# A change to a kernel

A Trainium2 kernel in raw Bass. Each change is traced through the code before it is run; then its result is given, and at the end why.

## The inputs

From the reference program:

~~~python
kernel_name = 'mk_decoder_preln_d2_seqx_r4_6996e3'
~~~

The reference program's inputs, by name, type and shape:

~~~text
x: float32 [32, 128, 256]
ctx_1024: float32 [32, 128, 256]
fside_BxS2_0: float32 [32, 128]
L0_attn_Wq: float32 [256, 256]
L0_attn_bq: float32 [256]
L0_attn_Wk: float32 [256, 256]
L0_attn_bk: float32 [256]
L0_attn_Wv: float32 [256, 256]
L0_attn_bv: float32 [256]
L0_attn_Wo: float32 [256, 256]
L0_attn_bo: float32 [256]
L0_attn_scale: float32 [1]
L0_xattn_Wq_w: float32 [256, 256]
L0_xattn_Wq_b: float32 [256]
L0_xattn_Wk_w: float32 [256, 256]
L0_xattn_Wk_b: float32 [256]
L0_xattn_Wv_w: float32 [256, 256]
L0_xattn_Wv_b: float32 [256]
L0_ffn_router_w: float32 [256, 8]
L0_ffn_router_b: float32 [8]
L0_ffn_expert_w: float32 [8, 256, 256]
L0_ffn_expert_b: float32 [8, 256]
L1_attn_W_qkv: float32 [256, 768]
L1_attn_W_out: float32 [256, 256]
L1_xattn_Wq: float32 [256, 256]
L1_xattn_Wkv: float32 [256, 512]
L1_xattn_Wo: float32 [256, 256]
L1_xattn_q_norm_w: float32 [16]
L1_xattn_k_norm_w: float32 [16]
L1_ffn_clip_x: float32 [1]
L1_ffn_clip_down: float32 [1]
L1_ffn_w_gate: float32 [704, 256]
L1_ffn_w_up: float32 [704, 256]
L1_ffn_w_down: float32 [256, 704]
~~~

## The kernel

This version passes the check below. Parts that the changes do not touch are left out, as marked.

~~~python
import numpy as np
import concourse.bass as bass
from concourse import mybir
from contextlib import ExitStack
F32 = mybir.dt.float32
BF16 = mybir.dt.bfloat16
F32R = mybir.dt.float32r
U32 = mybir.dt.uint32
I32 = mybir.dt.int32
ALU = mybir.AluOpType
ACT = mybir.ActivationFunctionType
AX = mybir.AxisListType
B, S, D = 32, 128, 256
P = 128
KC = D // P
H, HD = 16, 16
# ... lines 17 to 31 left out
ROW_BUFS = 8
# ... lines 33 to 35 left out
def waits(eng, sem, value):
    if isinstance(value, int) and value <= 0:
        return
    eng.wait_ge(sem, value)
# ... lines 40 to 58 left out
def seq(x, b):
    if isinstance(b, int):
        return x[:, b, :]
    return x[:, bass.ds(b, 1), :].rearrange("p a d -> p (a d)")
# ... lines 63 to 66 left out
class Norm:
    def __init__(self, ctx, nc, name, sem):
        self.stats = ctx.enter_context(nc.sbuf_tensor(f"{name}_stats", [P, 2, 6], F32))
        self.mean_var = ctx.enter_context(nc.sbuf_tensor(f"{name}_mean_var", [P, 2, 2], F32))
        self.var_eps = ctx.enter_context(nc.sbuf_tensor(f"{name}_var_eps", [P, 2, 1], F32))
        self.rstd = ctx.enter_context(nc.sbuf_tensor(f"{name}_rstd", [P, 2, 1], F32))
        self.mean_done = sem("mean_done")
        self.eps_added = sem("eps_added")
        self.rstd_done = sem("rstd_done")
def norm_statistics(dve, n, k, x, b, par, waited=False):
    if not waited:
        waits(dve, n.rstd_done, b - 1)
    dve.bn_stats(n.stats[:, par, :], seq(x, b))
    dve.drain()
    dve.bn_aggr(n.mean_var[:, par, :], n.stats[:, par, :]).then_inc(n.mean_done, 1)
def norm_rstd(pool, n, k, b, par):
    pool.wait_ge(n.mean_done, b + 1)
    pool.tensor_tensor(n.var_eps[:, par, :], n.mean_var[:, par, 1:2], k.eps[:, 0:1], ALU.add).then_inc(n.eps_added, 1)
    pool.wait_ge(n.eps_added, b + 1)
    pool.tensor_tensor(n.rstd[:, par, :], n.var_eps[:, par, :], k.minus_half[:, 0:1],
                       ALU.pow).then_inc(n.rstd_done, 1)
def heads_attention(nc, name, x, k, w_in, w_out, qkv_bias=None, out_bias=None, mask=None, mask_from=(0, 0),
                    keep=None, mask_by_dve=False, rope=None, batch_rope=None, ctx_t=None, scale=1.0,
                    loads=(), x_arrives={}, pool_after=None, fold=None, fill=None,
                    gathered=None, fetch=None):
    XN, PR, QK, SC, PV = 1, 2, 3, 4, 5
    with ExitStack() as ctx:
        sems, held = [], ExitStack()
        def sb(n, shape, dt=F32):
            return ctx.enter_context(nc.sbuf_tensor(f"{name}_{n}", shape, dt))
        def bank(n):
            return ctx.enter_context(nc.psum_tensor(f"{name}_{n}", [P, 512], F32))
        def sem(n):
            sems.append(held.enter_context(nc.semaphore(f"{name}_{n}")))
            return sems[-1]
        split = isinstance(w_in, tuple)
        rotated = rope is not None or batch_rope is not None
        late = batch_rope is not None
# ... lines 105 to 110 stand in the diff
        if x_split:
            xn_low = sb("xn_low", [P, 2, KC, S], F32R)
            xn_low_done = sem("xn_low_done")
        if ctx_t is not None:
# ... lines 115 to 120 left out
        if rotated:
            qk = sb("qk", [P, 2 * D])
            by_cos = sb("by_cos", [P, 2 * D])
            by_sin = sb("by_sin", [P, 2 * D])
            qk_rot = sb("qk_rot", [P, 2 * D])
        if late:
            squares = sb("squares", [P, 2 * D])
# ... lines 128 to 135 stand in the diff
            row_added = sem("row_added")
        q_t = sb("q_t", [P, 2, KC, S])
        k_t = sb("k_t", [P, 2, 2, KC, S])
        v = sb("v", [P, 4, H, 2 * HD])
# ... lines 140 to 144 left out
        share = sb("share", [P, H])
# ... lines 146 to 152 left out
        vm_bank, qk_bank, turn_bank, o_bank = map(bank, ("vm_bank", "qk_bank", "turn_bank", "o_bank"))
        v_p, neg_max_p = vm_bank[:, 0:D], vm_bank[:, D:D + S]
        xn_tp = (vm_bank if late else turn_bank)[:, 0:D]
        o_tp, out_p = o_bank[:, 0:D], o_bank[:, D:2 * D]
        o_rows = o_bank[:].rearrange("p (h d) -> p h d", d=2 * HD)
        (v_ready, xn_done, xn_tp_done, xn_t_done, qk_p_done, v_p_done, v_done, qk_done, cos_done,
         sin_done, rot_done, qkt_p_done, qk_t_done, scores_done, max_done, high_done, parts_done,
         max_p_done, max_t_done, shifted, exp_done, zeroed, pv_done, o_wide_done, o_rows_done,
         share_done, o_n_done, o_tp_done, o_t_done, out_p_done, x_biased, x_done) = map(sem, (
             "v_ready", "xn_done", "xn_tp_done", "xn_t_done", "qk_p_done", "v_p_done", "v_done",
# ... lines 163 to 168 left out
        def upto(n):
            return min(n, B) if isinstance(n, int) else n
        if ctx_t is None:
            @block.sync
            def _(sp):
                clear_former(sp, k)
                if fetch is not None:
                    fetch(sp)
                if fill is not None:
# ... lines 178 to 183 left out
        else:
            @block.sync
            def _(sp):
                def load(b, par):
                    waits(sp, c_low_done if split else v_p_done, b - 1)
                    src = ctx_t[b] if isinstance(b, int) else \
                        ctx_t[bass.ds(b, 1)].rearrange("a d t -> (a d) t")
# ... lines 191 to 199 left out
        def _(pe):
            for s, n in loads:
                pe.wait_ge(s, n)
            def turn_x(b, par):
                pe.wait_ge(xn_done, b + 1)
                if late:
# ... lines 206 to 215 left out
                last.then_inc(xn_tp_done, 1)
            def project_qk(b, par):
                pe.wait_ge(xn_t_done, b + 1)
                waits(pe, qk_t_done if not rotated else squared if late else qk_done, b)
# ... lines 220 to 325 left out
            def weighted_values(b, vbuf):
                pe.wait_ge(exp_done if mask is None else zeroed, 4 * b + 4)
# ... lines 328 to 372 left out
            def body(t, phase, live):
                if live(SC):
                    scores(t - SC, (phase - SC) % 2)
                if live(PV):
                    weighted_values(t - PV, (phase - PV) % 4)
                if live(XN):
                    turn_x(t - XN, (phase - XN) % 2)
                if live(PR):
                    project_qk(t - PR, (phase - PR) % 2)
                if live(PV):
                    turn_o(t - PV)
                if live(QK) and late:
                    turn_qk(t - QK)
                if live(SC):
                    turn_max(t - SC)
                    scores_turned(t - SC, (phase - SC) % 2)
# ... lines 389 to 391 left out
                if live(PR):
                    project_v(t - PR, (phase - PR) % 2)
                if live(PV):
                    project_out(t - PV)
                if live(PR) and rotated and not late:
                    turn_qk(t - PR)
                if fold is not None and isinstance(t, int) and t == B + 2:
# ... lines 399 to 401 left out
        def _(dve):
# ... lines 403 to 415 left out
            def max_parts(b):
# ... lines 417 to 420 left out
                dve.tensor_tensor(neg_max_parts[:, :, 4:8], neg_max[:],
                                  neg_max_parts[:, :, 0:4].bitcast(F32), ALU.subtract
# ... lines 423 to 428 left out
            def by_cosines(b, tab):
                dve.wait_ge(qk_done, b + 1)
                waits(dve, rot_done, b)
                cos = tab[:, 0:2 * HD].rearrange("p (a d) -> p a d", a=2)
                dve.tensor_tensor(by_cos[:].rearrange("p (a h d) -> p a h d", a=2, h=H),
# ... lines 434 to 439 stand in the diff
                    dve.memset(neg_max_parts[:].bitcast(F32), 0.0)
# ... lines 441 to 467 stand in the diff
                if live(QK) and late:
                    b = t - QK
                    dve.wait_ge(rms_done, b + 1)
                    dve.wait_ge(turned, b + 1)
                    waits(dve, qkt_p_done, b)
                    dve.tensor_tensor(qk_rot[:].rearrange("p (h d) -> p h d", d=HD),
                                      by_cos[:].rearrange("p (h d) -> p h d", d=HD),
                                      rms[:, :, None].broadcast_to([P, 2 * H, HD]),
                                      ALU.mult).then_inc(rot_done, 1)
# ... lines 477 to 479 left out
                if live(PR) and rotated and not late:
                    b = t - PR
# ... lines 482 to 485 left out
                if live(PR) and late:
                    b = t - PR
                    dve.wait_ge(squared, b + 1)
                    waits(dve, rms_done, b)
# ... lines 490 to 492 left out
                    dve.tensor_tensor(mean_sq[:], sum_sq[:], k.rms_eps[:], ALU.add).then_inc(rms_eps, 1)
                if live(PV):
                    b = t - PV
                    dve.wait_ge(o_rows_done, b + 1)
                    dve.reciprocal(share[:], o_rows[:, :, HD]).then_inc(share_done, 1)
                    dve.wait_ge(share_done, b + 1)
                    waits(dve, o_tp_done, b)
# ... lines 500 to 505 stand in the diff
                    by_cosines(t - PR, seq(batch_rope, t - PR))
                if live(XN) and x_split:
                    b = t - XN
                    dve.wait_ge(xn_t_done, b + 1)
                    waits(dve, v_p_done, b - 1)
                    dve.tensor_tensor(xn_low[:, xp, :, :].rearrange("p c t -> p (c t)"), xn_tp,
                                      xn_t[:, xp, :, :].rearrange("p c t -> p (c t)").bitcast(F32),
                                      ALU.subtract).then_inc(xn_low_done, 1)
                if live(XN) and split and late:
                    b = t - XN
                    dve.wait_ge(c_high_done, b + 1)
                    waits(dve, v_p_done, b - 1)
                    dve.tensor_tensor(c_low[:, xp, :, :].rearrange("p c t -> p (c t)"),
                                      c_t[:, xp, :, :].rearrange("p c t -> p (c t)"),
                                      c_high[:, xp, :, :].rearrange("p c t -> p (c t)").bitcast(F32),
                                      ALU.subtract).then_inc(c_low_done, 1)
                if live(PV) and turn_by_dve:
# ... lines 523 to 526 left out
                if live(PR) and rotated:
                    b = t - PR
                    dve.wait_ge(sin_done, b + 1)
                    dve.wait_ge(cos_done, b + 1)
                    if not late:
                        waits(dve, qkt_p_done, b)
# ... lines 533 to 538 stand in the diff
                    waits(dve, pv_done, 4 * b - 12)
                    if isinstance(t, int) and t == PR:
                        dve.wait_ge(v_ready, 2)
                    dve.tensor_tensor(v[:, (phase - PR) % 4, :, 0:HD],
# ... lines 543 to 545 left out
                if live(SC) and keep is not None:
                    zero_hidden(t - SC, 0)
                    zero_hidden(t - SC, 1)
                if live(PV):
                    b = t - PV
                    dve.wait_ge(out_p_done, b + 1)
                    if out_bias is not None:
                        dve.wait_ge(x_biased, b + 1)
                    dve.tensor_tensor(seq(x, b), out_p, seq(x, b), ALU.add).then_inc(x_done, 1)
                if live(SC) and keep is not None:
# ... lines 556 to 559 left out
        def _(act):
            def exps(b, g):
                act.wait_ge(shifted, 4 * b + g + 1)
                waits(act, pv_done, 4 * b)
                act.activation(probs_t[:, g, :, :].rearrange("p j s -> p (j s)"), score_banks[g][:],
                               ACT.Exp).then_inc(exp_done, 1)
            def copy_qk_t(b, par):
                src = turn_bank if rotated else qk_bank
                act.wait_ge(qkt_p_done if rotated else qk_p_done, b + 1)
                waits(act, shifted, 4 * b - 4)
                act.activation(q_t[:, par, :, :].rearrange("p c t -> p (c t)"), src[:, 0:2 * S],
                               ACT.Copy, scale=scale)
                for half, kept in enumerate((k.even_rows, k.odd_rows)):
                    last = act.activation(k_t[:, par, half, :, :].rearrange("p c t -> p (c t)"),
                                          src[:, 2 * S:4 * S], ACT.Copy, scale=kept[:, 0:1])
                last.then_inc(qk_t_done, 1)
            def body(t, phase, live):
                xp = (phase - XN) % 2
                if live(QK) and not late:
                    copy_qk_t(t - QK, (phase - QK) % 2)
                if live(XN) and ctx_t is not None and split:
                    b = t - XN
# ... lines 582 to 591 left out
                if live(XN):
                    b = t - XN
                    act.wait_ge(xn_tp_done, b + 1)
# ... lines 595 to 597 left out
                if live(PR) and late:
                    b = t - PR
# ... lines 600 to 604 left out
                    act.activation(squares[:], qk_bank[:], ACT.Square).then_inc(squared, 1)
                if live(SC):
# ... lines 607 to 609 left out
                    for j, kept in enumerate((k.even_parts, k.odd_parts)):
                        last = act.activation(neg_max_t[:, j, :], neg_max_p, ACT.Copy, scale=kept)
                    last.then_inc(max_t_done, 1)
                if live(QK) and late:
                    copy_qk_t(t - QK, (phase - QK) % 2)
                if live(SC):
                    exps(t - SC, 0)
                if live(PV) and not turn_by_dve:
                    b = t - PV
                    act.wait_ge(o_tp_done, b + 1)
                    waits(act, out_p_done, b)
                    act.activation(o_t[:].rearrange("p c t -> p (c t)"), o_tp,
                                   ACT.Copy).then_inc(o_t_done, 1)
# ... lines 623 to 628 stand in the diff
                        act.wait_ge(v_ready, 2)
                    act.wait_ge(v_p_done, b + 1)
                    waits(act, pv_done, 4 * b - 12)
                    act.activation(v[:, (phase - PR) % 4, :, 0:HD],
                                   v_p.rearrange("p (h d) -> p h d", d=HD), ACT.Copy).then_inc(v_done, 1)
                if fold is not None and isinstance(t, int) and t == B + 2:
                    act.wait_ge(fold.product_done, 1)
                    act.activation(fold.w_qk[:].rearrange("p c n -> p (c n)"), qk_bank[:], ACT.Copy)
# ... lines 637 to 642 stand in the diff
            def gather(b):
                waits(pool, row_added, b - 3)
                pool.indirect_dma_start(row_in[:, b % 4, :], None, rows_out,
# ... lines 646 to 655 stand in the diff
                    pool.tensor_tensor(seq(x, b), seq(x, b), out_bias[:], ALU.add
                                       ).then_inc(x_biased, 1)
                if live(PR) and rotated:
                    b = t - PR
                    pool.wait_ge(qk_done, b + 1)
                    waits(pool, turned if late else rot_done, b)
                    tab = rope if not late else seq(batch_rope, b)
                    sin = tab[:, 2 * HD:4 * HD].rearrange("p (a f d) -> p a f d", a=2, f=2)
                    dst = by_sin[:].rearrange("p (a h f d) -> p a h f d", a=2, h=H, f=2)
                    src = qk[:].rearrange("p (a h f d) -> p a h f d", a=2, h=H, f=2)
                    for f in range(2):
                        last = pool.tensor_tensor(dst[:, :, :, f, :], src[:, :, :, 1 - f, :],
                                                  sin[:, :, f, :][:, :, None, :].broadcast_to(
                                                      [P, 2, H, HD // 2]), ALU.mult)
                    last.then_inc(sin_done, 1)
                if live(SC) and by_position:
                    b = t - SC
                    for g in range(HG):
                        pool.wait_ge(exp_done, 4 * b + g + 1)
                        pool.tensor_tensor(arrived[:, g:g + 1], k.eps[:, 0:1], k.eps[:, 0:1], ALU.add)
                        pool.affine_select(probs_t[:, g, :, :], probs_t[:, g, :, :], [[0, 4], [1, S]],
                                           ALU.is_ge, 0.0, base=0, channel_multiplier=-1
# ... lines 678 to 694 stand in the diff
                pool_after(pool)
        blocks.close()
        hand_on(k, sems, held)
def context_attention(nc, name, x, k, w_qk, row_weights, columns, w_v, v_bias, ctx_t, loads,
                      pool_after=None):
    with ExitStack() as ctx:
        sems, held = [], ExitStack()
        def sb(n, shape, dt=F32):
            return ctx.enter_context(nc.sbuf_tensor(f"{name}_{n}", shape, dt))
        def bank(n):
            return ctx.enter_context(nc.psum_tensor(f"{name}_{n}", [P, 512], F32))
# ... lines 706 to 708 left out
        norm = Norm(ctx, nc, name, sem)
        by_weights = sb("by_weights", [P, D])
        row_sum = sb("row_sum", [P, 2, 1])
        xn = sb("xn", [P, 2, D])
# ... lines 713 to 723 left out
        xn_bank, q_bank, v_bank, score_bank, pt_bank, out_bank = map(
# ... lines 725 to 727 left out
        (xn_done, xn_tp_done, xn_t_done, q_p_done, row_sum_done, row_done, v_p_done, v_done, q_t_done,
         scores_done, max_done, shift_done, exp_done, share_done, pt_p_done, pt_done, out_p_done,
         x_done) = map(
             sem, ("xn_done", "xn_tp_done", "xn_t_done", "q_p_done", "row_sum_done", "row_done",
# ... lines 732 to 736 left out
        def _(sp):
            def load(b, buf):
                waits(sp, scores_done, b - 3)
                src = ctx_t[b] if isinstance(b, int) else \
                    ctx_t[bass.ds(b, 1)].rearrange("a d t -> (a d) t")
                sp.dma_start(c_t[:, buf, :, :], src.rearrange("(c p) t -> p c t", p=P)
                             ).then_inc(c_loaded[buf], 16)
# ... lines 744 to 750 left out
        def _(pe):
            for s, n in loads:
                pe.wait_ge(s, n)
            def body(t, phase, live):
                par, other = phase % 2, 1 - phase % 2
                if live(1):
                    b = t - 1
                    pe.wait_ge(xn_done, b + 1)
                    waits(pe, xn_t_done, b)
                    for c in range(KC):
                        last = pe.transpose(xn_tp[:, c * S:(c + 1) * S],
                                            xn[:, other, c * P:(c + 1) * P], k.ident[:])
                    last.then_inc(xn_tp_done, 1)
# ... lines 764 to 777 left out
                if live(1):
# ... lines 779 to 787 left out
                    buf = (phase - 1) % 4
                    pe.wait_ge(c_loaded[buf], 4 * (b - buf) + 16)
# ... lines 790 to 803 left out
        def _(dve):
            norm_statistics(dve, norm, k, x, 0, 0)
            def body(t, phase, live):
# ... lines 807 to 818 left out
                if live(0):
                    dve.wait_ge(norm.rstd_done, t + 1)
                    waits(dve, xn_tp_done, t - 1)
                    dve.tensor_scalar(xn[:, par, :], seq(x, t), norm.mean_var[:, par, 0:1],
                                      norm.rstd[:, par, :], ALU.subtract, ALU.mult
                                      ).then_inc(xn_done, 1)
# ... lines 825 to 839 left out
                if live(0):
                    dve.wait_ge(xn_done, t + 1)
# ... lines 842 to 846 left out
                if live(2):
                    b = t - 2
                    dve.wait_ge(exp_done, b + 1)
                    dve.reciprocal(share[:, (phase - 2) % 4, :], total[:, par, :]).then_inc(share_done, 1)
# ... lines 851 to 856 left out
                if live(3):
# ... lines 858 to 860 left out
                    dve.scalar_tensor_tensor(seq(x, b), out_bank[:, 0:D], share[:, (phase - 3) % 4, :],
                                             seq(x, b), ALU.mult, ALU.add).then_inc(x_done, 1)
            pipeline(dve, body, 4, 4)
        @block.scalar
        def _(act):
            def body(t, phase, live):
                par, other = phase % 2, 1 - phase % 2
                if live(1):
                    b = t - 1
                    act.wait_ge(xn_tp_done, b + 1)
# ... lines 871 to 881 left out
                if live(1):
# ... lines 883 to 885 left out
                    for f in range(KC):
                        last = act.activation(q_t[:, other, f, :], q_p[:, f * S:(f + 1) * S],
                                              ACT.Identity, bias=columns[:, f:f + 1],
                                              scale=D ** -0.5)
# ... lines 890 to 902 left out
def experts(nc, name, x, k, w_router, router_bias, w_experts, expert_bias, rows_in, rows_out,
            zero_filled, scattered, y_stored, slots, gates, loads, pool_after=None, act_first=None):
    with ExitStack() as ctx:
        sems, held = [], ExitStack()
        def sb(n, shape, dt=F32):
            return ctx.enter_context(nc.sbuf_tensor(f"{name}_{n}", shape, dt))
        def bank(n):
            return ctx.enter_context(nc.psum_tensor(f"{name}_{n}", [P, 512], F32))
# ... lines 911 to 914 left out
        mean_var = sb("mean_var", [P, 4, 2])
        var_eps = sb("var_eps", [P, 4, 1])
        rstd = sb("rstd", [P, 4, 1])
        xn = sb("xn", [P, ROW_BUFS, D])
# ... lines 919 to 928 left out
        before = sb("before", [P, 2, E], BF16)
# ... lines 930 to 954 left out
        (mean_done, eps_added, rstd_done, xn_done, xn_tp_done, xn_t_done, logits_p_done, logits_done,
# ... lines 956 to 958 left out
         out_done, y_done) = map(sem, (
# ... lines 960 to 982 left out
        def _(pe):
            for s, n in loads:
                pe.wait_ge(s, n)
            for t in periods:
                b = t - 1
                if 0 <= b < B:
                    pe.wait_ge(xn_done, b + 1)
# ... lines 990 to 993 left out
                    last.then_inc(xn_tp_done, 1)
# ... lines 995 to 1041 left out
        def _(dve):
            def statistics(b):
                waits(dve, rstd_done, (b - 4) // 2 + 1)
                dve.bn_stats(stats[:, b % 2, :], x[:, b, :])
            def mean_and_variance(b):
                dve.drain()
                dve.bn_aggr(mean_var[:, b % 4, :], stats[:, b % 2, :]).then_inc(mean_done, 1)
# ... lines 1049 to 1056 left out
            for t in periods:
# ... lines 1058 to 1062 left out
                if t < B:
                    dve.wait_ge(rstd_done, t // 2 + 1)
                    waits(dve, xn_tp_done, t - ROW_BUFS + 1)
                    if t >= ROW_BUFS:
                        dve.wait_ge(scattered[t % ROW_BUFS], 16 * (t // ROW_BUFS))
                    dve.tensor_scalar(xn[:, t % ROW_BUFS, :], x[:, t, :], mean_var[:, t % 4, 0:1],
                                      rstd[:, t % 4, :], ALU.subtract, ALU.mult
                                      ).then_inc(xn_done, 1)
# ... lines 1071 to 1086 left out
                if t + 3 < B:
                    waits(dve, xn_done, t)
# ... lines 1089 to 1139 left out
            dve.tensor_tensor(bias_parts[32:64, :], bias_rows[32:64, :],
                              bias_parts[32:64, :].bitcast(F32), ALU.subtract).then_inc(bias_done, 1)
# ... lines 1142 to 1150 left out
            for i in range(TILES + 1):
                if i < TILES:
                    dve.wait_ge(high_done, i + 1)
                    waits(dve, out_done, i - 1)
                    dve.tensor_tensor(xt_low[:, i % 2, :, :].rearrange("p c t -> p (c t)"),
                                      turn_banks[i % 2][:, 0:D],
                                      xt_high[:, i % 2, :, :].rearrange("p c t -> p (c t)").bitcast(F32),
                                      ALU.subtract).then_inc(low_done, 1)
# ... lines 1159 to 1161 left out
        def _(act):
            if act_first is not None:
                act_first(act)
            for b in range(B):
                act.wait_ge(xn_tp_done, b + 1)
# ... lines 1167 to 1172 left out
            act.activation(powers[:].rearrange("p b e -> p (b e)"),
                           logits[:].rearrange("p b e -> p (b e)"), ACT.Exp).then_inc(exp_done, 1)
# ... lines 1175 to 1188 left out
        def _(pool):
            def pair_rstd(j):
                pair = slice(2 * j % 4, 2 * j % 4 + 2)
                pool.wait_ge(mean_done, 2 * j + 2)
                waits(pool, xn_done, 2 * j - 2)
# ... lines 1194 to 1197 left out
                pool.tensor_tensor(rstd[:, pair, :], var_eps[:, pair, :],
                                   k.minus_half[:, 0:2, None], ALU.pow).then_inc(rstd_done, 1)
            pair_rstd(0)
            pool.wait_ge(zero_filled, 16 * FILLS)
            for t in periods:
# ... lines 1203 to 1205 left out
                if 0 <= b < B:
                    pool.wait_ge(slot_done, b + 1)
                    pool.indirect_dma_start(
                        rows_in, bass.IndirectOffsetOnAxis(ap=slots_in[:, b:b + 1], axis=0),
                        xn[:, b % ROW_BUFS, :], None).then_inc(scattered[b % ROW_BUFS], 16)
# ... lines 1211 to 1222 left out
def quantised_ffn(nc, name, x, k, w_gate, w_up, w_down, clips, out, loads):
    with ExitStack() as ctx:
        def sb(n, shape, dt=F32, c=ctx):
            return c.enter_context(nc.sbuf_tensor(f"{name}_{n}", shape, dt))
        def bank(n, c, dt=F32):
            return c.enter_context(nc.psum_tensor(f"{name}_{n}", [P, 2048 // (4 if dt == F32 else 2)], dt))
        def sem(n):
            return ctx.enter_context(nc.semaphore(f"{name}_{n}"))
# ... lines 1231 to 1261 left out
        with ExitStack() as part:
            norm = Norm(part, nc, name, sem)
# ... lines 1264 to 1268 left out
            scale = dict(gate=gate_scale, up=up_scale, down=down_scale)
# ... lines 1270 to 1317 left out
            def _(act):
                act.activation(exps[:], clips[:], ACT.Exp, scale=-1.0).then_inc(sig_exp, 1)
                for number, n in enumerate(names):
                    act.wait_ge(inverted, number + 1)
                    for c in range(shapes[n][1]):
                        last = act.activation(raw[n][:, c, :], raw[n][:, c, :], ACT.Copy, bias=ROUND,
                                              scale=inverse[n][:, c:c + 1])
# ... lines 1325 to 1348 left out
            def _(dve):
# ... lines 1350 to 1355 left out
                def body(t, par, live):
                    if live(0):
                        norm_statistics(dve, norm, k, x, t, par)
                    if live(1):
                        b = t - 1
                        dve.wait_ge(norm.rstd_done, b + 1)
                        dve.tensor_scalar(seq(flat, b), seq(x, b), norm.mean_var[:, 1 - par, 0:1],
                                          norm.rstd[:, 1 - par, :], ALU.subtract, ALU.mult
                                          ).then_inc(xn_done, 1)
                    if live(2):
                        b = t - 2
                        dve.wait_ge(xn_done, b + 1)
# ... lines 1368 to 1374 left out
                for number, n in enumerate(names):
# ... lines 1376 to 1380 left out
                    dve.reciprocal(inverse[n][:], scale[n][:]).then_inc(inverted, 1)
                for c in range(KC):
                    dve.tensor_scalar(diagonal[:, c, :], k.ident[:], down_scale[:, c:c + 1], None,
                                      ALU.mult).then_inc(diag_done, 1)
# ... lines 1385 to 1405 left out
        with ExitStack() as part:
# ... lines 1407 to 1451 left out
            def _(act):
                def body(t, par, live):
# ... lines 1454 to 1473 left out
                    if live(0):
                        act.activation(unit(xn_all, t), unit(xn_all, t), ACT.Copy, bias=ROUND,
                                       scale=act_inverse[:, 0:1]).then_inc(scaled, 1)
# ... lines 1477 to 1490 left out
            def _(dve):
                dve.memset(hidden_max[:], 0.0).then_inc(zeroed, 1)
                dve.wait_ge(zeroed, 1)
                def body(t, par, live):
# ... lines 1495 to 1499 left out
                    if live(3):
                        u = t - 3
                        for i in range(IC):
# ... lines 1503 to 1513 left out
                            dve.scalar_tensor_tensor(dst, up_banks[i % 3][0:r, :],
                                                     up_scale[0:r, i:i + 1], silu[0:r, i % 3, :],
                                                     ALU.mult, ALU.mult).then_inc(hidden_done, 1)
# ... lines 1517 to 1527 left out
                dve.tensor_scalar(act_scale[:, 1:2], max_bank[:, P:P + 1], sig[:, 1:2], 1.0 / QMAX,
                                  ALU.mult, ALU.mult).then_inc(sc, 1)
# ... lines 1530 to 1534 left out
        with ExitStack() as part:
# ... lines 1536 to 1538 left out
            h_scaled, h_clipped, h_ints_done, down_done, addend_done, x_done = map(sem, (
# ... lines 1540 to 1549 left out
            def _(dve):
                def body(t, par, live):
                    if live(0):
                        for r, lo, hi in parts:
                            h = hidden_part(t, r, lo, hi)
                            dve.tensor_scalar(h, h, act_inverse[0:r, 1:2], ROUND,
                                              ALU.mult, ALU.add).then_inc(h_scaled, 1)
# ... lines 1557 to 1562 left out
                    if live(1):
                        u = t - 1
                        for s in range(U):
# ... lines 1566 to 1568 left out
                            dve.tensor_tensor(addend[:, s, :], out_banks[s][:, 0:D], down_row[:],
                                              ALU.mult).then_inc(addend_done, 1)
# ... lines 1571 to 1596 left out
            def _(pool):
                def body(t, par, live):
                    for s in range(U):
                        n = U * t + s
                        pool.wait_ge(addend_done, n + 1)
                        pool.tensor_tensor(seq(x, n), seq(x, n), addend[:, s, :], ALU.add
# ... lines 1603 to 1616 left out
def decoder(nc, a, out):
    with ExitStack() as ctx:
        def sb(n, shape, dt=F32, c=ctx):
            return c.enter_context(nc.sbuf_tensor(n, shape, dt))
        def sem(n):
            return ctx.enter_context(nc.semaphore(n))
# ... lines 1623 to 1635 left out
            table[n] for n in ("ident", "even_rows", "odd_rows", "iota", "even_parts", "odd_parts"))
        k.earlier, k.region, k.region_start, k.upto, k.tile_no = (
            table[n] for n in ("earlier", "region", "region_start", "upto", "tile_no"))
        k.ident_bf = sb("ident_bf", [P, P], BF16)
# ... lines 1640 to 1645 stand in the diff
        x_loaded = [sem("x_loaded0"), sem("x_loaded1")]
        k.constants_done = sem("constants_done")
        with ExitStack() as early:
            def big(n, shape, dt=F32):
# ... lines 1650 to 1673 left out
            row_loaded = [sem(f"row_loaded{i}") for i in range(4)]
            slots = big("slots", [P, B], U32)
            gates = big("gates", [P, B])
            rows_in = nc.dram_tensor("rows_in", (ROWS, D), F32, kind="Internal").ap()
            rows_out = nc.dram_tensor("rows_out", (TILES * S, D), F32, kind="Internal").ap()
# ... lines 1679 to 1692 left out
            def halve(pool, n, chunks):
                pool.wait_ge(loaded[n][0], 16)
                for c in chunks:
                    pool.tensor_copy(high[n][:, c, :], weights[n][:, c, :]).then_inc(halved[n], 1)
                    pool.wait_ge(halved[n], 2 * c + 1)
                    pool.tensor_tensor(low[n][:, c, :], weights[n][:, c, :],
                                       high[n][:, c, :].bitcast(F32), ALU.subtract
# ... lines 1700 to 1709 left out
            def rope_angles(pool):
                sine, cosine, turns, part = (rope_parts[i] for i in (7, 3, 0, 1))
                step(pool, pool.tensor_tensor(sine, pos[:, :, None].broadcast_to([P, B, HD // 2]),
                                              table["freq"][:, None, :].broadcast_to([P, B, HD // 2]),
                                              ALU.mult))
                step(pool, pool.tensor_scalar(turns, sine, 1.0 / TWO_PI, ROUND, ALU.mult, ALU.add))
                step(pool, pool.tensor_scalar(turns, turns, -ROUND, None, ALU.add))
                for part_of in PI_PARTS:
                    step(pool, pool.tensor_scalar(part, turns, -part_of, None, ALU.mult))
# ... lines 1719 to 1721 left out
                step(pool, pool.tensor_scalar(turns, cosine, 1.0 / TWO_PI, ROUND, ALU.mult, ALU.add))
                step(pool, pool.tensor_scalar(turns, turns, -ROUND, -TWO_PI, ALU.add, ALU.mult))
# ... lines 1724 to 1729 left out
            def rope_table(pool):
                half = HD // 2
                pool.wait_ge(sines_done, 2)
                step(pool, pool.tensor_scalar(rope_parts[6], rope_parts[7], -1.0, None, ALU.mult))
                step(pool, pool.tensor_scalar(norm_w[:, 1, :], norm_w[:, 1, :], HD ** 0.5, None, ALU.mult))
                for to, source in ((0, 3), (1, 3), (2, 3), (3, 3), (4, 6), (5, 7), (6, 6), (7, 7)):
                    which, f = to % 4 // 2, (to if to < 4 else 1 - to) % 2
                    w = norm_w[:, which, f * half:(f + 1) * half]
                    step(pool, pool.tensor_tensor(rope_parts[to], rope_parts[source],
                                                  w[:, None, :].broadcast_to([P, B, half]), ALU.mult))
# ... lines 1740 to 1745 left out
            with ExitStack() as part:
                scale = sb("l0_scale", [P, 1], F32, part)
# ... lines 1748 to 1751 left out
                smalls = [(tables[:], a["tables"]), (scale[:], spread(a["L0_scale"], 1)),
# ... lines 1753 to 1778 left out
                        act.dma_start(dst, src).then_inc(small[i], 16)
                @block.vector
                def _(dve):
# ... lines 1782 to 1787 stand in the diff
                        dve.wait_ge(s, 16)
                    dve.tensor_copy(k.ident_bf[:], k.ident[:])
                    dve.tensor_copy(k.pick[:], table["pick"][:, :, None].broadcast_to([P, 2, S]))
                    dve.tensor_copy(causal[:], table["causal"].rearrange("p (a s) -> p a s", a=2))
                    dve.tensor_copy(window[:], table["window"].rearrange("p (a s) -> p a s", a=2))
                    for lo in (0, 2 * HD):
                        dve.tensor_scalar(l0_rope[:, lo:lo + HD], l0_rope[:, lo:lo + HD], scale[:],
                                          None, ALU.mult)
                    for s in small[2:] + row_loads:
                        dve.wait_ge(s, 16)
                    dve.tensor_tensor(fold.products[:], l0_xattn_bq[:], l0_xattn_bk[:], ALU.mult
# ... lines 1799 to 1815 left out
            experts(nc, "l0f", x, k, w["L0_router"], rows_of["L0_router_b"], (high["L0_experts"], low["L0_experts"]),
                    a["L0_expert_b"], rows_in, rows_out, zero_filled, scattered, y_stored, slots, gates,
                    [loaded["L0_router"], (halved["L0_experts"], 2 * KC)],
                    pool_after=lambda pool: halve(pool, "L1_xattn_w_in", range(KC)), act_first=rope_waves)
            heads_attention(nc, "l1a", x, k, w["L1_attn_w_in"], w["L1_attn_w_out"], mask=window, keep=table["keep"],
                            gathered=(rows_out, y_stored, row_loaded, slots, gates),
                            scale=HD ** -0.5, loads=[loaded["L1_attn_w_in"], loaded["L1_attn_w_out"]],
# ... lines 1823 to 1850 left out
def kernel(**inputs):
# ... lines 1852 to 1856 left out
    order = _np.arange(D).reshape(H, HD // 2, 2).transpose(0, 2, 1).reshape(D)
# ... lines 1858 to 1892 left out
~~~

## The check

Each version is built for the chip and then run in the instruction-level simulator with its race detector on. The run must end, and the outputs must be finite and agree with the reference within bounds. A version can fail by a data race, a semaphore race, a deadlock, NaN or inf, wrong values, a read of memory that it has not written, or a refusal by the build. The simulator fills memory that was never written with NaN and refuses most reads of bytes that still belong to an earlier tile.

## Change 1, to the kernel above

~~~diff
--- before.py
+++ after.py
@@ -105,6 +105,7 @@
         x_split = split and not late
         turn_by_dve = qkv_bias is None
         by_position = mask is not None and keep is None
+        ahead = turn_by_dve
         norm = Norm(ctx, nc, name, sem)
         xn = sb("xn", [P, 2, D])
         xn_t = sb("xn_t", [P, 2, KC, S], F32R if x_split else F32)
@@ -128,8 +129,13 @@
             sum_sq = sb("sum_sq", [P, 2 * H])
             mean_sq = sb("mean_sq", [P, 2 * H])
             rms = sb("rms", [P, 2 * H])
+            log_sq = sb("log_sq", [P, 2 * H])
+            root = sb("root", [P, 2 * H])
+            half_root_sq = sb("half_root_sq", [P, 2 * H])
             squared, summed, rms_eps, rms_done, turned = map(
                 sem, ("squared", "summed", "rms_eps", "rms_done", "turned"))
+            logged, rooted, root_squared, error_done, factor_done = map(
+                sem, ("logged", "rooted", "root_squared", "error_done", "factor_done"))
         if gathered is not None:
             rows_out, y_stored, row_loaded, slots, gates = gathered
             row_in = sb("row_in", [P, 4, D])
@@ -434,6 +440,29 @@
                                   qk[:].rearrange("p (a h d) -> p a h d", a=2, h=H),
                                   cos[:, :, None, :].broadcast_to([P, 2, H, HD]),
                                   ALU.mult).then_inc(cos_done, 1)
+            def add_row(b, buf):
+                dve.wait_ge(row_loaded[buf], 4 * (b - buf) + 16)
+                gate = gates[:, b:b + 1] if isinstance(b, int) else gates[:, bass.ds(b, 1)]
+                dve.scalar_tensor_tensor(seq(x, b), row_in[:, buf, :], gate, seq(x, b),
+                                         ALU.mult, ALU.add).then_inc(row_added, 1)
+            def next_norm(t, phase, live):
+                par = phase % 2
+                if live(-1) and gathered is not None:
+                    add_row(t + 1, (phase + 1) % 4)
+                    dve.wait_ge(row_added, t + 2)
+                if live(0):
+                    dve.wait_ge(norm.rstd_done, t + 1)
+                    waits(dve, xn_tp_done, t - 1)
+                    dve.tensor_scalar(xn[:, par, :], seq(x, t), norm.mean_var[:, par, 0:1],
+                                      norm.rstd[:, par, :], ALU.subtract, ALU.mult
+                                      ).then_inc(xn_done, 1)
+                if live(-1):
+                    norm_statistics(dve, norm, k, x, t + 1, 1 - par, waited=gathered is not None)
+            if gathered is not None:
+                add_row(0, 0)
+                dve.wait_ge(row_added, 1)
+            if ahead:
+                norm_statistics(dve, norm, k, x, 0, 0)
             def body(t, phase, live):
                 par, xp = phase % 2, (phase - XN) % 2
                 if isinstance(t, int) and t == 0:
@@ -441,27 +470,18 @@
                     dve.memset(v[:], 0.0).then_inc(v_ready, 1)
                     dve.wait_ge(v_ready, 1)
                     dve.memset(v[:, :, :, HD:HD + 1], 1.0).then_inc(v_ready, 1)
-                if live(0) and gathered is not None:
-                    buf = phase % 4
-                    dve.wait_ge(row_loaded[buf], 4 * (t - buf) + 16)
-                    gate = gates[:, t:t + 1] if isinstance(t, int) else gates[:, bass.ds(t, 1)]
-                    dve.scalar_tensor_tensor(seq(x, t), row_in[:, buf, :], gate, seq(x, t),
-                                             ALU.mult, ALU.add).then_inc(row_added, 1)
-                    dve.wait_ge(row_added, t + 1)
-                    waits(dve, xn_done, t - 1)
-                if live(XN):
+                if not ahead and live(XN):
                     b = t - XN
                     dve.wait_ge(norm.rstd_done, b + 1)
                     waits(dve, xn_tp_done, b - 1)
                     dve.tensor_scalar(xn[:, xp, :], seq(x, b), norm.mean_var[:, xp, 0:1],
                                       norm.rstd[:, xp, :], ALU.subtract, ALU.mult
                                       ).then_inc(xn_done, 1)
-                if live(0):
+                if not ahead and live(0):
                     if isinstance(t, int) and t in x_arrives:
                         dve.wait_ge(x_arrives[t], 16)
-                    if gathered is None:
-                        waits(dve, xn_done, t - 1)
-                    norm_statistics(dve, norm, k, x, t, par, waited=gathered is not None)
+                    waits(dve, xn_done, t - 1)
+                    norm_statistics(dve, norm, k, x, t, par)
                 if live(SC):
                     for g in range(HG - 1):
                         head_max(t - SC, g)
@@ -500,6 +520,8 @@
                     dve.tensor_tensor(o_n[:].rearrange("p (h d) -> p h d", d=HD), o_rows[:, :, 0:HD],
                                       share[:, :, None].broadcast_to([P, H, HD]), ALU.mult
                                       ).then_inc(o_n_done, 1)
+                if not rotated:
+                    next_norm(t, phase, live)
                 if live(PR) and rotated and not late:
                     by_cosines(t - PR, rope)
                 if live(PR) and late:
@@ -533,6 +555,8 @@
                         dve.tensor_tensor(qk_rot[:], by_cos[:], by_sin[:], ALU.add).then_inc(rot_done, 1)
                     else:
                         dve.tensor_tensor(by_cos[:], by_cos[:], by_sin[:], ALU.add).then_inc(turned, 1)
+                if late:
+                    next_norm(t, phase, live)
                 if live(PR) and qkv_bias is not None:
                     b = t - PR
                     dve.wait_ge(v_p_done, b + 1)
@@ -623,6 +647,17 @@
                 if live(SC):
                     for g in range(1, HG):
                         exps(t - SC, g)
+                if live(PR) and late:
+                    b = t - PR
+                    act.wait_ge(rms_eps, b + 1)
+                    waits(act, rooted, b)
+                    act.activation(log_sq[:], mean_sq[:], ACT.Ln).then_inc(logged, 1)
+                    act.wait_ge(logged, b + 1)
+                    waits(act, rms_done, b)
+                    act.activation(root[:], log_sq[:], ACT.Exp, scale=-0.5).then_inc(rooted, 1)
+                    act.wait_ge(rooted, b + 1)
+                    act.activation(half_root_sq[:], root[:], ACT.Square, scale=0.5 ** 0.5
+                                   ).then_inc(root_squared, 1)
                 if live(PR) and qkv_bias is None:
                     b = t - PR
                     if isinstance(t, int) and t == PR:
@@ -637,6 +672,8 @@
                     act.activation(fold.row_weights[:], turn_bank[:, 0:D], ACT.Copy, scale=D ** -0.5)
                     act.activation(fold.columns[:], turn_bank[:, D:D + KC + 1], ACT.Copy,
                                    scale=D ** -0.5).then_inc(fold.folded, 1)
+            if late:
+                act.preload_act_table_set("natural_log_exp_and_others")
             pipeline(act, body, PV + 1, 4)
         @block.gpsimd
         def _(pool):
@@ -646,10 +683,12 @@
                                         bass.IndirectOffsetOnAxis(ap=slots[:, b:b + 1], axis=0)
                                         ).then_inc(row_loaded[b % 4], 16)
             def body(t, phase, live):
+                if live(-1) and not rotated:
+                    norm_rstd(pool, norm, k, t + 1, (phase + 1) % 2)
+                if live(0) and not ahead:
+                    norm_rstd(pool, norm, k, t, phase % 2)
                 if gathered is not None and t + 4 < B:
                     gather(t + 4)
-                if live(0):
-                    norm_rstd(pool, norm, k, t, phase % 2)
                 if live(XN) and out_bias is not None:
                     b = t - XN
                     pool.wait_ge(xn_done, b + 1)
@@ -678,17 +717,31 @@
                                            ).then_inc(zeroed, 1)
                 if live(PR) and late:
                     b = t - PR
-                    pool.wait_ge(rms_eps, b + 1)
+                    pool.wait_ge(root_squared, b + 1)
+                    waits(pool, factor_done, b)
+                    pool.tensor_tensor(half_root_sq[:], mean_sq[:], half_root_sq[:], ALU.mult
+                                       ).then_inc(error_done, 1)
+                    pool.wait_ge(error_done, b + 1)
+                    waits(pool, rms_done, b)
+                    pool.tensor_tensor(half_root_sq[:], k.three_halves[:], half_root_sq[:], ALU.subtract
+                                       ).then_inc(factor_done, 1)
+                    pool.wait_ge(factor_done, b + 1)
                     waits(pool, rot_done, b)
-                    pool.tensor_tensor(rms[:], mean_sq[:], k.minus_half[:, 0:2 * H],
-                                       ALU.pow).then_inc(rms_done, 1)
+                    pool.tensor_tensor(rms[:], root[:], half_root_sq[:], ALU.mult).then_inc(rms_done, 1)
+                if live(-1) and late:
+                    norm_rstd(pool, norm, k, t + 1, (phase + 1) % 2)
             if gathered is None:
+                if ahead:
+                    norm_rstd(pool, norm, k, 0, 0)
                 pipeline(pool, body, PV + 1, 4)
             else:
                 for i in range(4):
                     pool.wait_ge(y_stored[i], 16 * len(range(i, TILES, 4)))
-                for b in range(4):
-                    gather(b)
+                gather(0)
+                gather(1)
+                norm_rstd(pool, norm, k, 0, 0)
+                gather(2)
+                gather(3)
                 for t in range(B + PV):
                     body(t, t % 4, lambda s, t=t: 0 <= t - s < B)
             if pool_after is not None:
@@ -1640,6 +1693,7 @@
         k.pick = sb("pick", [P, 2, S], F32R)
         k.ones = sb("ones", [P, P])
         k.minus_half = sb("minus_half", [P, 2 * H])
+        k.three_halves = sb("three_halves", [P, 2 * H])
         k.eps = sb("eps", [P, 1])
         k.rms_eps = sb("rms_eps", [P, 2 * H])
         clips = sb("clips", [P, 2])
@@ -1782,6 +1836,7 @@
                     dve.memset(k.ones[:], 1.0)
                     dve.memset(zeros[:], 0.0)
                     dve.memset(k.minus_half[:], -0.5)
+                    dve.memset(k.three_halves[:], 1.5)
                     dve.memset(k.eps[:], EPS)
                     dve.memset(k.rms_eps[:], HD * RMS_EPS)
                     for s in small[0:2]:
~~~

### Trace

1. The hunks, in order.
- `ahead = turn_by_dve`, true where `qkv_bias is None`.
- Late only: `log_sq`, `root`, `half_root_sq`, each [P, 32] F32, and five semaphores `logged`, `rooted`, `root_squared`, `error_done`, `factor_done`.
- DVE: `add_row`, `next_norm` and a preamble for row 0. They touch `row_in`, `x`, `norm.*`, `xn`, `row_added`, `xn_done`.
- DVE body: the gathered block is removed, and the old norm code is kept only under `not ahead`.
- `next_norm` is called after `o_n` if not rotated, and after `turned` if late.
- ACT: an Ln, Exp, Square chain per PR item, and a table preload if late.
- Pool: `norm_rstd` is moved one item ahead. The `pow` becomes three tensor_tensor ops. Row 0 is handled before the loop.
- `k.three_halves` [P, 32] is allocated and memset to 1.5.

2. Which calls take which branch? A rotated, non-late call with `ahead` true would never reach `next_norm`. The call printed in part is "l1a": `mask=window, keep=table["keep"]`, `gathered=`, with no rope on the printed lines. The `batch_rope` call is late. The code has a DVE path for `qkv_bias is not None` and the `rope` path that reads `l0_rope`. The arguments of the layer 0 call are left out. If it carries the bias, `ahead` is false there and `x_arrives` is still honoured. The printed lines show no call that contradicts this, but they do not prove it.

3. Does `live(-1)` stop at the end? In the gathered Pool loop, `0 <= t - s < B` with s = -1 gives t+1 < 32, so t = 30 is last. `pipeline` itself is left out. `context_attention` also calls `norm_statistics(dve, norm, k, x, 0, 0)` before its body, and its `live(0)` needs `rstd_done` of t+1. Statistics one item ahead are therefore already needed under the same `pipeline`, though the lines that guard them are left out.

4. l1a, first trips. Pool issues `gather(0)` and `gather(1)`, then `norm_rstd(0)` waits `mean_done` 1. DVE runs `add_row(0, 0)`, waiting `row_loaded[0]` 4*0+16 = 16, then `row_added` 1, then the statistics, which raise `mean_done` to 1. That wait needs only gather 0, so there is no cycle. DVE body 0: `add_row(1, 1)` waits `row_loaded[1]` 16; then `rstd_done` 1, xn[0], statistics of row 1 into slot 1. Pool body 0: `norm_rstd(1)` waits `mean_done` 2, then `gather(4)` waits `row_added` 1.
Middle, t = 10: row 11, buffer 3, 4*(11-3)+16 = 48, the third load of buffer 3. Gather 14 waits `row_added` 11, so row 10 in buffer 2 has been read. Last, t = 30: row 31, buffer 3, 4*28+16 = 128, the eighth load. At t = 31 only xn is made. Counts agree.

5. The removed `waits(dve, xn_done, t - 1)` kept bn_aggr off a `mean_var` slot still being read, and kept Pool off `rstd`. In body t, slot 1-par was last read by the `tensor_scalar` of t-1. Is the rewrite for t+1 ordered? `norm_statistics` holds `dve.drain()` between bn_stats and bn_aggr, and the Trainium skill says of PSUM guarding that a drain waits for the engine to go fully idle. The read is over before bn_aggr writes. bn_aggr then raises `mean_done`, which Pool awaits before it rewrites `rstd` or `var_eps`. The Pool reads of the old slot are covered by `rstd_done >= t+1` in `live(0)`. `stats[1-par]` was read by the bn_aggr of t-1, whose `mean_done` stands behind that same `rstd_done`. `waited=True` skips only a weaker wait, of value t. Closed by `dve.drain()`.

6. `xn` slots. At t = 10 DVE writes xn[0], last transposed for item 8; `waits(dve, xn_tp_done, t - 1)` asks 9, exactly item 8. PE reads item 10 in its body 11, par (phase-1)%2 = 0, after `xn_done` 11. Row 10 of `x` was finished in body 9 under `row_added` 11. This closes.

7. Now that xn is ready sooner, does PE reach a bank too early? `turn_x(t-1)` stays in PE body t, after all of PE body t-1. DVE ops that now follow xn in body t-1 are `xn_low`, the o_t copy and the final add. For the last two the bank is `o_bank`, which `turn_x` does not write. `xn_low` reads `turn_bank`, but only under `x_split`, which l1a's printed weights do not show to be on. In the late case `xn_tp` lies in `vm_bank`, which DVE does not read for `c_low`; ACT reads v_p there, and PE's guard after `if late:` is left out. ACT's v copy keeps its semaphore `v_done`.

8. Late arithmetic. Let m = `mean_sq`. Ln then Exp with scale -0.5 gives y = m^-0.5. Square with scale 0.5**0.5 gives 0.5y². Pool multiplies by m, takes 1.5 minus that, and multiplies by y: one Newton step. m carries a positive epsilon, so Ln is finite. Operand order `three_halves - half_root_sq` is right. All operands are SBUF, legal for Pool.

9. Late hazards, b = 10. `mean_sq` is rewritten by DVE only after `waits(dve, rms_done, b)`, which lies after both readers of item 9, Ln and Pool's product. `log_sq` waits `rooted` 10, the Exp of item 9. `root` waits `rms_done` 10, the last Pool read of `root`, and of `half_root_sq` as well, so Square's write is free. Exp to Square is bridged by `rooted` 11. Pool waits `root_squared` 11, and ACT had already waited `rooted` 11 before issuing Square, so `root` is visible. Each in-place Pool step is separated by `error_done` 11 and `factor_done` 11. `rms` waits `rot_done` 10, the DVE read of item 9. Each semaphore has one producer. All close.

10. Late deadlock test. DVE body t's `next_norm` needs `rstd_done` t+1, from the end of Pool body t-1. That waits `root_squared` for t-3, from ACT body t-1, after `exps(t-1-SC)` and after `rms_eps` of DVE body t-1. PE body t-1 needs `rot_done` and `o_n_done` from DVE body t-1 and `c_low_done` from DVE body t-2, all before DVE body t. Pool's `norm_rstd(t)` needs `mean_done` t+1, from DVE body t-1's `next_norm`, whose `rstd_done` wait needs only Pool body t-2; the `sin_done` that DVE body t-1 awaits before it comes earlier in Pool body t-1. Pool's `rot_done` wait for item t-4 in its body t-1 is met by DVE body t-1's QK part. At t = 0, `norm_rstd(pool, norm, k, 0, 0)` stands before the pipeline and DVE's statistics 0 before its own. No cycle.

11. Tables and constants. The Trainium skill names `natural_log_exp_and_others` as holding both exp and ln, and says cheap functions such as copy are in every set. Square is not listed there by name; the skill says a back-end pass loads a needed set. `preload_act_table_set` is called before the pipeline; its definition is not printed. `three_halves` is memset in the opening DVE block beside `minus_half`, long before layer 1. Growth is 384 + 128 bytes per partition, too small to sum.

12. Weighing. No printed line gives a fault. The riskiest new access is bn_aggr rewriting `mean_var` without the `xn_done` wait, and `dve.drain()` closes it. What remains open is the left-out `pipeline`, the layer 0 arguments and the preload call. The forecast is a pass.

Verdict before the run: it passes the check (chance of passing: 82 in 100).

### Result

The version passed the check. It also gave the right result on a Trainium2 chip.

## Why change 1 passed

A near version read memory that it had not written, or went out of bounds:

~~~text
RuntimeError: Attempt to read data for sbuf tensor three_halves (id: 12) accessed memory that's uninitialized
~~~

From that version to this one:

~~~diff
--- before.py
+++ after.py
@@ -1837,4 +1837,5 @@
                     dve.memset(zeros[:], 0.0)
                     dve.memset(k.minus_half[:], -0.5)
+                    dve.memset(k.three_halves[:], 1.5)
                     dve.memset(k.eps[:], EPS)
                     dve.memset(k.rms_eps[:], HD * RMS_EPS)
~~~

The new buffer that could most easily have been left without a writer is `k.three_halves`. It is allocated as `sb("three_halves", [P, 2 * H])`, and its printed reader is the late Pool step `pool.tensor_tensor(half_root_sq[:], k.three_halves[:], half_root_sq[:], ALU.subtract)`. An allocation writes nothing, and no computed result ever lands there. The line that keeps it right is `dve.memset(k.three_halves[:], 1.5)`, in the opening vector block beside the memset of `k.minus_half`. It covers the whole tensor, so all 32 columns hold 1.5 when Pool forms 1.5 minus half of m·y².

The near version differs by that line alone, and its message names `three_halves` as uninitialized memory. The deciding rule comes from the check: a version can fail by a read of memory that it has not written.

The moved norm work also holds on the printed lines. `dve.drain()` stands between the `tensor_scalar` that reads the old `mean_var` slot and the bn_aggr that refills it one step later, and `norm.rstd_done` at t + 1 covers Pool's reads of that slot. Removing the drain was not run.

The trace in hindsight. The forecast was right. Step 11 met the line that the near version lacks, the `three_halves` memset, though step 12 ranked the `mean_var` rewrite as the riskier access. Steps 4, 5 and 9 recount correctly: waits of 48 and 128 on `row_loaded[3]`, the drain before bn_aggr, and the single-producer chain of the late root. Step 7's list of the DVE operations that now follow xn is short: l1a passes `keep`, so the printed `zero_hidden(t - SC, 0)` and `zero_hidden(t - SC, 1)` also come after `next_norm`. What they touch is left out, and the pass shows no fault from them. Steps 2, 3 and 7 leaned on left-out lines: the layer 0 arguments, `pipeline`, and the guard after `if late:`; step 11 leaned on the preload call, whose definition is not printed. The pass settles that none of these fails in the simulator; the run on the chip gave the right result too.

To carry over. When a change replaces an operation with one that reads a new constant buffer, find the line that fills the whole buffer before its first reader, since the allocation alone leaves it unwritten.
